# Synchronisation of the gate activation stage in a hand-scheduled AdaLN, selective-scan and FFN kernel

A Trainium2 kernel in raw Bass, reviewed for correctness before it was run.

## The reference

~~~python
import numpy as np
import jax
import jax.numpy as jnp
def _softmax(x, axis=-1):
    return jax.nn.softmax(x, axis=axis)
def _gelu(x):
    return jax.nn.gelu(x, approximate=True)
def _silu(x):
    return jax.nn.silu(x)
def _sigmoid(x):
    return jax.nn.sigmoid(x)
def _layernorm(x, axis=-1, eps=1e-05):
    m = jnp.mean(x, axis=axis, keepdims=True)
    v = jnp.var(x, axis=axis, keepdims=True)
    return (x - m) / jnp.sqrt(v + eps)
def _scatter_add(tgt, idx, src, axis=0):
    return tgt.at[idx].add(src)
def _segment_sum(src, seg, n):
    return jax.ops.segment_sum(src, seg, n)
kernel_name = 'mk_adaln_d1_jaxref_r8_edb1f9'
def setup_inputs(seed: int=0):
    np.random.seed(seed)
    _w = jnp.asarray
    def _L0_attn_setup():
        import jax, jax.numpy as jnp
        import numpy as np
        D_INNER = 256
        D_STATE = 16
        DT_RANK = 128
        def _selective_ssm(x, A_log, D_param, x_proj_w, dt_proj_w, dt_proj_b):
            B, L, D = x.shape
            N = D_STATE
            x_dbl = jnp.einsum('bld,ed->ble', x, x_proj_w)
            dt, B_in, C_in = jnp.split(x_dbl, [DT_RANK, DT_RANK + N], axis=-1)
            delta = jax.nn.softplus(jnp.einsum('blr,dr->bld', dt, dt_proj_w) + dt_proj_b)
            A = -jnp.exp(A_log)
            xT = jnp.transpose(x, (1, 0, 2))
            dT = jnp.transpose(delta, (1, 0, 2))
            BT = jnp.transpose(B_in, (1, 0, 2))
            CT = jnp.transpose(C_in, (1, 0, 2))
            def step(h, inp):
                x_t, dt_t, B_t, C_t = inp
                dA = jnp.exp(dt_t[..., None] * A[None])
                dBx = dt_t[..., None] * B_t[:, None, :] * x_t[..., None]
                h = dA * h + dBx
                y_t = jnp.einsum('bdn,bn->bd', h, C_t) + D_param * x_t
                return (h, y_t)
            h0 = jnp.zeros((B, D, N), dtype=x.dtype)
            _, ys = jax.lax.scan(step, h0, (xT, dT, BT, CT))
            return jnp.transpose(ys, (1, 0, 2))
        key = jax.random.key(seed)
        k = jax.random.split(key, 6)
        B, L = (4, 512)
        x = jax.random.normal(k[0], (B, L, D_INNER), dtype=jnp.float32)
        A_log = jnp.log(jnp.broadcast_to(jnp.arange(1, D_STATE + 1, dtype=jnp.float32)[None, :], (D_INNER, D_STATE)))
        D_param = jnp.ones((D_INNER,), dtype=jnp.float32)
        fan_in = D_INNER
        bound = 1.0 / np.sqrt(fan_in)
        x_proj_w = jax.random.uniform(k[1], (DT_RANK + 2 * D_STATE, D_INNER), minval=-bound, maxval=bound, dtype=jnp.float32)
        bound2 = 1.0 / np.sqrt(DT_RANK)
        dt_proj_w = jax.random.uniform(k[2], (D_INNER, DT_RANK), minval=-bound2, maxval=bound2, dtype=jnp.float32)
        dt_init = jnp.exp(jax.random.uniform(k[3], (D_INNER,), dtype=jnp.float32) * (np.log(0.1) - np.log(0.001)) + np.log(0.001))
        dt_proj_b = jnp.log(jnp.exp(dt_init) - 1.0)
        return {'x': x, 'A_log': A_log, 'D_param': D_param, 'x_proj_w': x_proj_w, 'dt_proj_w': dt_proj_w, 'dt_proj_b': dt_proj_b}
    _L0_attn_in = _L0_attn_setup()
    def _L0_ffn_setup():
        import jax, jax.numpy as jnp
        import numpy as np
        HIDDEN = 256
        INTER = 704
        B, S = (2, 256)
        def _ternary(key, shape):
            return jax.random.randint(key, shape, -1, 2).astype(jnp.float32)
        key = jax.random.key(seed)
        ks = jax.random.split(key, 7)
        x = jax.random.normal(ks[0], (B, S, HIDDEN), dtype=jnp.float32)
        gate_w = _ternary(ks[1], (INTER, HIDDEN))
        up_w = _ternary(ks[2], (INTER, HIDDEN))
        down_w = _ternary(ks[3], (HIDDEN, INTER))
        gate_s = jax.random.uniform(ks[4], (INTER,), minval=0.01, maxval=0.1, dtype=jnp.float32)
        up_s = jax.random.uniform(ks[5], (INTER,), minval=0.01, maxval=0.1, dtype=jnp.float32)
        down_s = jax.random.uniform(ks[6], (HIDDEN,), minval=0.01, maxval=0.1, dtype=jnp.float32)
        return {'x': x, 'gate_w': gate_w, 'up_w': up_w, 'down_w': down_w, 'gate_s': gate_s, 'up_s': up_s, 'down_s': down_s}
    _L0_ffn_in = _L0_ffn_setup()
    _L0_c = _w((lambda *s: np.random.randn(*s).astype(np.float32) * 0.05)(1, 256))
    _L0_wmod = _w((lambda *s: np.random.randn(*s).astype(np.float32) * 0.05)(256, 6 * 256) * 256 ** (-0.5))
    _d = {'L0_attn_x': _L0_attn_in['x'], 'L0_attn_A_log': _L0_attn_in['A_log'], 'L0_attn_D_param': _L0_attn_in['D_param'], 'L0_attn_x_proj_w': _L0_attn_in['x_proj_w'], 'L0_attn_dt_proj_w': _L0_attn_in['dt_proj_w'], 'L0_attn_dt_proj_b': _L0_attn_in['dt_proj_b'], 'L0_ffn_gate_w': _L0_ffn_in['gate_w'], 'L0_ffn_up_w': _L0_ffn_in['up_w'], 'L0_ffn_down_w': _L0_ffn_in['down_w'], 'L0_ffn_gate_s': _L0_ffn_in['gate_s'], 'L0_ffn_up_s': _L0_ffn_in['up_s'], 'L0_ffn_down_s': _L0_ffn_in['down_s'], 'L0_c': _L0_c, 'L0_wmod': _L0_wmod}
    _x0 = _d['L0_attn_x']
    _d['L0_attn_x'] = jax.random.normal(jax.random.fold_in(jax.random.key(seed), 1), (1, 2048, 256), dtype=_x0.dtype)
    del _x0
    return _d
def reference(L0_attn_x, L0_attn_A_log, L0_attn_D_param, L0_attn_x_proj_w, L0_attn_dt_proj_w, L0_attn_dt_proj_b, L0_ffn_gate_w, L0_ffn_up_w, L0_ffn_down_w, L0_ffn_gate_s, L0_ffn_up_s, L0_ffn_down_s, L0_c, L0_wmod):
    def _L0_attn_ref(x, A_log, D_param, x_proj_w, dt_proj_w, dt_proj_b):
        import jax, jax.numpy as jnp
        import numpy as np
        D_INNER = 256
        D_STATE = 16
        DT_RANK = 128
        def _selective_ssm(x, A_log, D_param, x_proj_w, dt_proj_w, dt_proj_b):
            B, L, D = x.shape
            N = D_STATE
            x_dbl = jnp.einsum('bld,ed->ble', x, x_proj_w)
            dt, B_in, C_in = jnp.split(x_dbl, [DT_RANK, DT_RANK + N], axis=-1)
            delta = jax.nn.softplus(jnp.einsum('blr,dr->bld', dt, dt_proj_w) + dt_proj_b)
            A = -jnp.exp(A_log)
            xT = jnp.transpose(x, (1, 0, 2))
            dT = jnp.transpose(delta, (1, 0, 2))
            BT = jnp.transpose(B_in, (1, 0, 2))
            CT = jnp.transpose(C_in, (1, 0, 2))
            def step(h, inp):
                x_t, dt_t, B_t, C_t = inp
                dA = jnp.exp(dt_t[..., None] * A[None])
                dBx = dt_t[..., None] * B_t[:, None, :] * x_t[..., None]
                h = dA * h + dBx
                y_t = jnp.einsum('bdn,bn->bd', h, C_t) + D_param * x_t
                return (h, y_t)
            h0 = jnp.zeros((B, D, N), dtype=x.dtype)
            _, ys = jax.lax.scan(step, h0, (xT, dT, BT, CT))
            return jnp.transpose(ys, (1, 0, 2))
        return _selective_ssm(x, A_log, D_param, x_proj_w, dt_proj_w, dt_proj_b)
    def _L0_ffn_ref(x, gate_w, up_w, down_w, gate_s, up_s, down_s):
        import jax, jax.numpy as jnp
        import numpy as np
        HIDDEN = 256
        INTER = 704
        B, S = (2, 256)
        def _ternary(key, shape):
            return jax.random.randint(key, shape, -1, 2).astype(jnp.float32)
        b, s, h = x.shape
        xf = x.reshape(b * s, h)
        g = jnp.einsum('th,ih->ti', xf, gate_w) * gate_s
        u = jnp.einsum('th,ih->ti', xf, up_w) * up_s
        hdn = jax.nn.silu(g) * u
        out = jnp.einsum('ti,hi->th', hdn, down_w) * down_s
        return out.reshape(b, s, -1)
    x = L0_attn_x
    mod = (_silu(L0_c) @ L0_wmod).reshape(L0_c.shape[0], 6, 1, -1)
    sa, ca, ga, sb, cb, gb = (mod[:, 0], mod[:, 1], mod[:, 2], mod[:, 3], mod[:, 4], mod[:, 5])
    ga = (2 * (ga >= 0) - 1) * jnp.maximum(jnp.abs(ga), 0.25)
    gb = (2 * (gb >= 0) - 1) * jnp.maximum(jnp.abs(gb), 0.25)
    h = _layernorm(x, axis=-1) * (1 + ca) + sa
    x = x + ga * _L0_attn_ref(h, L0_attn_A_log, L0_attn_D_param, L0_attn_x_proj_w, L0_attn_dt_proj_w, L0_attn_dt_proj_b)
    h = _layernorm(x, axis=-1) * (1 + cb) + sb
    x = x + gb * _L0_ffn_ref(h, L0_ffn_gate_w, L0_ffn_up_w, L0_ffn_down_w, L0_ffn_gate_s, L0_ffn_up_s, L0_ffn_down_s)
    return x
_drawn_inputs = setup_inputs
def setup_inputs(seed=0):
    import zlib
    import numpy as np
    out = dict(_drawn_inputs(seed))
    spreads = {'L0_attn_D_param': (1.0, 0.2)}
    factors = {}
    for name, (base, spread) in spreads.items():
        noise = np.random.default_rng([zlib.crc32(name.encode()), seed]).standard_normal(out[name].shape)
        drawn = base * np.exp(spread * noise) if base else spread * noise
        out[name] = jnp.asarray(drawn.astype(out[name].dtype))
    for name, factor in factors.items():
        out[name] = (out[name] * factor).astype(out[name].dtype)
    return out
~~~

## The kernel before

This version failed with a data race:

~~~text
RaceCondition: Single-core race (core 0)
READ(gates) without proper synchronization with prior op WRITE(gates) which is Activation instruction #111, but this READ is only synchronized with Activation instructions through #107.
Prior Instruction I-583 : ACT Activation wait:S[side_full2]>=11 out=[dt.float32@gates_set+2048:[[3072, 128], [1, 256]]] in=[dt.float32@side2_set:[[512, 128], [1, 256]], 0, dt.float32@pack_sb_set+40:[[49, 128], [1, 1]], 0] func=ActivationFunctionType.Copy  update:S[side_free2]++1
Current Instruction I-587 : ACT Activation out=[dt.float32@gates_set:[[3072, 128], [512, 5], [1, 256]]] in=[dt.float32@gates_set:[[3072, 128], [512, 5], [1, 256]], 0, 1, 0] func=ActivationFunctionType.Silu 
~~~

~~~python
import concourse.bass as bass
import concourse.mybir as mybir
from contextlib import ExitStack
F32 = mybir.dt.float32
ALU = mybir.AluOpType
ACT = mybir.ActivationFunctionType
P = 128
T = 2048
D = 256
HALVES = D // P
N = 16
R = 128
INTER = 704
FULL = INTER // P
REST = INTER - FULL * P
EPS = 1e-5
EXP_CAP = 1e17
CHUNK = [256, 512, 512, 512, 256]
NCH = len(CHUNK)
TOK0 = [sum(CHUNK[:c]) for c in range(NCH)]
NBLK = [s // P for s in CHUNK]
BLK0 = [t // P for t in TOK0]
NPAIR = [b // 2 for b in NBLK]
PAIR0 = [b // 2 for b in BLK0]
COL_ALOG = 0
COL_D = COL_ALOG + HALVES * N
COL_DTB = COL_D + HALVES
COL_GS = COL_DTB + HALVES
COL_US = COL_GS + FULL + 1
COL_C = COL_US + FULL
NPACK = COL_C + HALVES
PLAN = {
    "vector": {
        0: ["L hdn3", "L hdn4", "K stats"], 1: ["K nmr"], 2: ["F stats"], 3: ["L out0", "F nmr"], 5: ["L out1"],
        8: ["F cap"], 9: ["F delta"], 12: ["F dterm", "K hdn5"], 13: ["K hdn0"], 14: ["K hdn1"], 15: ["K hdn2"],
    },
    "gpsimd": {0: ["K rstd"], 2: ["F rstd"]},
    "scalar": {
        2: ["K xn"], 3: ["K h2", "K gate0"], 4: ["K gate1", "F xn"], 5: ["F hmod"],
        6: ["F dt", "K gate2"], 7: ["F bT"], 8: ["F exp"], 9: ["F ln", "K gate3"],
        11: ["F c", "K gate4", "K mixed", "K silu"],
    },
    "tensor": {
        0: ["L up4"], 1: ["L down0"], 2: ["L down1", "K h2T", "K gate0"], 3: ["L down2", "K gate1"],
        4: ["L down3", "F xT"], 5: ["F dt", "K gate2"], 6: ["F bT"], 7: ["F z"], 8: ["K gate3"],
        10: ["F c", "K gate4", "K mixed"], 11: ["F dterm"], 12: ["K up0"], 13: ["K up1"], 14: ["K up2"],
        15: ["K up3"],
    },
    "sync": {0: ["B 1"], 3: ["L out0"], 4: ["B 2"], 5: ["L out1"], 7: ["F bT"], 8: ["B 3"], 12: ["B 4"]},
}
FIRST_F = -1
LAST = NCH + 1
def side_tasks(engine, step, slot):
    for task in PLAN[engine].get(slot, []):
        kind, name = task.split(" ")
        chunk = {"F": step + 1, "K": step - 1, "L": step - 2}.get(kind, step)
        if 0 <= chunk < NCH:
            if name in ("down2", "down3", "out1") and NBLK[chunk] < 4:
                continue
            yield kind, name, chunk
def bank_uses():
    order = ["mod"]
    for step in range(FIRST_F, LAST + 1):
        for slot in range(N):
            for kind, name, c in side_tasks("tensor", step, slot):
                key = f"{kind} {name}".replace("L", "K")
                if key in ("F xT", "F z", "K h2T"):
                    order += [(key, c, h) for h in range(HALVES)]
                elif key == "F dterm":
                    order += [(key, c, q) for q in range(NPAIR[c])]
                elif name[:4] == "down":
                    blk = int(name[-1])
                    if blk % 2 == 0:
                        order.append(("K down", c, blk // 2))
                else:
                    order.append((key, c, 0))
        if step == FIRST_F:
            order.append("gb row")
    return {use: i for i, use in enumerate(order)}
def adaln_block(nc, x, wmod, pack, down_s, xprojT, dtprojT, gateT, upT, downT, out):
    USE = bank_uses()
    SIDE = 3
    RING_HT = 3
    RING_DRIVE = 3
    RING_B = 2
    GROUP = 4
    MAXC = max(CHUNK)
    ctx = ExitStack()
    with ctx:
        def sb(name, shape):
            return ctx.enter_context(nc.sbuf_tensor(name, shape, F32))
        def bank(name):
            return ctx.enter_context(nc.psum_tensor(name, [P, 512], F32))
        def sem(name):
            return ctx.enter_context(nc.semaphore(name))
        wmod_sb = sb("wmod_sb", [P, HALVES, 6 * D])
        pack_sb = sb("pack_sb", [P, NPACK])
        xproj_sb = sb("xproj_sb", [P, HALVES, R + 2 * N])
        dtproj_sb = sb("dtproj_sb", [P, D])
        gate_sb = sb("gate_sb", [P, HALVES, INTER])
        up_sb = sb("up_sb", [P, HALVES, INTER])
        mixed_sb = sb("mixed_sb", [P, HALVES, 2 * REST])
        down_sb = sb("down_sb", [P, FULL + 1, D])
        gbds = sb("gbds", [P, D])
        ident = sb("ident", [P, P])
        A = sb("A", [P, HALVES * N])
        sigc = sb("sigc", [P, HALVES])
        silc = sb("silc", [P, HALVES])
        silc_wide = sb("silc_wide", [P, HALVES, P])
        mod = sb("mod", [P, 12])
        sgn = sb("sgn", [P, HALVES])
        ga = sb("ga", [P, HALVES])
        gaD = sb("gaD", [P, HALVES])
        diag_gaD = sb("diag_gaD", [P, HALVES, P])
        row_sgn = sb("row_sgn", [P, D])
        row_abs = sb("row_abs", [P, D])
        minus_half = sb("minus_half", [P, 4])
        resid = sb("resid", [P, T // P, D])
        stats = {k: sb(f"stats_{k}", [P, 4, 6]) for k in "FK"}
        meanvar = {k: sb(f"meanvar_{k}", [P, 4, 2]) for k in "FK"}
        vareps = {k: sb(f"vareps_{k}", [P, 4]) for k in "FK"}
        rstd = {k: sb(f"rstd_{k}", [P, 4]) for k in "FK"}
        nmr = {k: sb(f"nmr_{k}", [P, 4]) for k in "FK"}
        xn = {k: sb(f"xn_{k}", [P, 4, D]) for k in "FK"}
        hmod = sb("hmod", [P, HALVES, MAXC])
        dt_sb = sb("dt_sb", [P, MAXC])
        bT_sb = sb("bT_sb", [N, MAXC])
        C_sb = sb("C_sb", [P, 2, 4, N])
        splus = sb("splus", [P, HALVES, MAXC])
        delta = sb("delta", [P, 2, HALVES, MAXC])
        u = sb("u", [P, 2, HALVES, MAXC])
        brow = [sb(f"brow{i}", [P, GROUP, MAXC]) for i in range(RING_B)]
        drive = [sb(f"drive{i}", [P, HALVES, MAXC]) for i in range(RING_DRIVE)]
        state = sb("state", [P, N, HALVES, MAXC])
        h2 = sb("h2", [P, HALVES, MAXC])
        gates = sb("gates", [P, FULL + 1, MAXC])
        up5 = sb("up5", [P, MAXC])
        bT_dram = nc.dram_tensor("bT_dram", (N, T), F32, kind="Internal").ap()
        decay = [bank(f"decay{i}") for i in range(2)]
        stateT = [bank(f"stateT{i}") for i in range(RING_HT)]
        side = [bank(f"side{i}") for i in range(SIDE)]
        x_loaded = [sem(f"x_loaded{c}") for c in range(NCH)]
        pack_loaded = sem("pack_loaded")
        wmod_loaded = sem("wmod_loaded")
        proj_loaded = sem("proj_loaded")
        ffn_loaded = sem("ffn_loaded")
        down_loaded = sem("down_loaded")
        ident_ready = sem("ident_ready")
        minus_half_ready = sem("minus_half_ready")
        expc_ready = sem("expc_ready")
        silc_steps = sem("silc_steps")
        A_exp_ready = sem("A_exp_ready")
        A_ready = sem("A_ready")
        mod_steps = sem("mod_steps")
        clamp_steps = sem("clamp_steps")
        down_scaled = sem("down_scaled")
        side_full = [sem(f"side_full{i}") for i in range(SIDE)]
        side_free = [sem(f"side_free{i}") for i in range(SIDE)]
        decay_ready = sem("decay_ready")
        drive_ready = sem("drive_ready")
        scan_done = sem("scan_done")
        stateT_ready = sem("stateT_ready")
        acc_done = sem("acc_done")
        brow_loaded = [sem(f"brow_loaded{i}") for i in range(RING_B)]
        bT_stored = sem("bT_stored")
        stats_ready = {k: sem(f"stats_ready_{k}") for k in "FK"}
        meanvar_ready = {k: sem(f"meanvar_ready_{k}") for k in "FK"}
        vareps_ready = {k: sem(f"vareps_ready_{k}") for k in "FK"}
        rstd_ready = {k: sem(f"rstd_ready_{k}") for k in "FK"}
        nmr_ready = {k: sem(f"nmr_ready_{k}") for k in "FK"}
        xn_ready = {k: sem(f"xn_ready_{k}") for k in "FK"}
        spexp_ready = sem("spexp_ready")
        spcap_ready = sem("spcap_ready")
        spln_ready = sem("spln_ready")
        u_ready = sem("u_ready")
        silu_ready = sem("silu_ready")
        hdn5_ready = sem("hdn5_ready")
        out_stored = sem("out_stored")
        def upto_scan(c, n, h):
            return (c * N + n) * HALVES + h + 1
        def upto_drive(c, n):
            return c * N + n + 1
        def pair_no(c, n, q):
            return PAIR0[c] * N + n * NPAIR[c] + q
        def upto_acc(c, n, b):
            return BLK0[c] * N + n * NBLK[c] + b + 1
        def last_of_pair(number):
            return 2 * (number + 1)
        def side_bank(use):
            return side[USE[use] % SIDE], USE[use] % SIDE, USE[use] // SIDE
        def emptied(use):
            return side_free[USE[use] % SIDE], USE[use] // SIDE + 1
        block = ctx.enter_context(nc.Block())
        steps = range(FIRST_F, LAST + 1)
        x_dram = x.rearrange("(b p) d -> p b d", p=P)
        out_dram = out.rearrange("(b p) d -> p b d", p=P)
        @block.sync
        def _(sp):
            def load_x(c):
                b0, b1 = BLK0[c], BLK0[c] + NBLK[c]
                sp.dma_start(resid[:, b0:b1, :], x_dram[:, b0:b1, :]).then_inc(x_loaded[c], 16)
            def load_brow(group):
                c, g = divmod(group, N // GROUP)
                if g == 0:
                    sp.wait_ge(bT_stored, 16 * (c + 1))
                if group >= RING_B:
                    sp.wait_ge(drive_ready, GROUP * (group - RING_B + 1))
                rows = bT_dram[g * GROUP:(g + 1) * GROUP, TOK0[c]:TOK0[c] + CHUNK[c]]
                sp.dma_start(brow[group % RING_B][:, :, 0:CHUNK[c]], rows.partition_broadcast(P))\
                  .then_inc(brow_loaded[group % RING_B], 16)
            load_x(0)
            sp.dma_start(xproj_sb[:, :, :], xprojT.rearrange("(k p) e -> p k e", p=P)).then_inc(proj_loaded, 16)
            sp.dma_start(dtproj_sb[:, :], dtprojT).then_inc(proj_loaded, 16)
            for c in range(1, NCH):
                load_x(c)
            for step in steps:
                for slot in range(N):
                    for kind, name, c in side_tasks("sync", step, slot):
                        if kind == "B" and 0 <= step < NCH:
                            g = int(name)
                            if g < N // GROUP:
                                load_brow(step * (N // GROUP) + g)
                            elif step + 1 < NCH:
                                load_brow((step + 1) * (N // GROUP))
                        elif kind == "F":
                            sp.wait_ge(*emptied(("F bT", c, 0)))
                            sp.dma_start(bT_dram[:, TOK0[c]:TOK0[c] + CHUNK[c]], bT_sb[:, 0:CHUNK[c]])\
                              .then_inc(bT_stored, 16)
                        elif kind == "L":
                            q = int(name[-1])
                            sp.wait_ge(*emptied(("K down", c, q)))
                            b = BLK0[c] + 2 * q
                            sp.dma_start(out_dram[:, b:b + 2, :], resid[:, b:b + 2, :]).then_inc(out_stored, 16)
                if step == FIRST_F:
                    load_brow(0)
            sp.wait_ge(out_stored, 16 * sum(NPAIR))
        @block.gpsimd
        def _(pool):
            nc.gpsimd.memset(ident[:, :], 0.0).then_inc(ident_ready, 1)
            nc.gpsimd.memset(minus_half[:, :], -0.5).then_inc(minus_half_ready, 1)
            pool.wait_ge(ident_ready, 1)
            nc.gpsimd.affine_select(out=ident[:, :], in_=ident[:, :], compare_op=ALU.not_equal, fill=1.0,
                                    base=0, pattern=[[-1, P]], channel_multiplier=1).then_inc(ident_ready, 1)
            pool.wait_ge(minus_half_ready, 1)
            def side_work(kind, name, c):
                nb = NBLK[c]
                if name == "rstd":
                    pool.wait_ge(meanvar_ready[kind], c + 1)
                    nc.gpsimd.tensor_scalar(vareps[kind][:, 0:nb], meanvar[kind][:, 0:nb, 1], EPS, 1.0,
                                            ALU.add, ALU.mult).then_inc(vareps_ready[kind], 1)
                    pool.wait_ge(vareps_ready[kind], c + 1)
                    nc.gpsimd.tensor_tensor(rstd[kind][:, 0:nb], vareps[kind][:, 0:nb], minus_half[:, 0:nb],
                                            ALU.pow).then_inc(rstd_ready[kind], 1)
            for step in steps:
                if step == 0:
                    pool.wait_ge(down_loaded, 48)
                    pool.wait_ge(mod_steps, 5)
                    nc.gpsimd.tensor_tensor(down_sb[:, 0:FULL, :], down_sb[:, 0:FULL, :],
                                            gbds[:, :].unsqueeze(1).to_broadcast([P, FULL, D]),
                                            ALU.mult).then_inc(down_scaled, 1)
                    pool.wait_ge(down_scaled, 1)
                    nc.gpsimd.tensor_tensor(down_sb[REST:P, FULL, :], down_sb[REST:P, FULL, :],
                                            gbds[REST:P, :], ALU.mult).then_inc(down_scaled, 1)
                    pool.wait_ge(down_scaled, 2)
                for n in range(N):
                    if 0 <= step < NCH:
                        c, S, j = step, CHUNK[step], step * N + n
                        if n == 0:
                            pool.wait_ge(u_ready, c + 1)
                        if n % GROUP == 0:
                            group = j // GROUP
                            pool.wait_ge(brow_loaded[group % RING_B], 16 * (group // RING_B + 1))
                        if j >= RING_DRIVE:
                            pool.wait_ge(scan_done, HALVES * (j - RING_DRIVE + 1))
                        b = brow[(j // GROUP) % RING_B][:, n % GROUP, 0:S]
                        nc.gpsimd.tensor_tensor(drive[j % RING_DRIVE][:, :, 0:S], u[:, c % 2, :, 0:S],
                                                b.unsqueeze(1).to_broadcast([P, HALVES, S]),
                                                ALU.mult).then_inc(drive_ready, 1)
                    for task in side_tasks("gpsimd", step, n):
                        side_work(*task)
        @block.scalar
        def _(act):
            act.dma_start(pack_sb[:, :], pack).then_inc(pack_loaded, 16)
            wmod_v = wmod.rearrange("(k p) e -> p k e", p=P)
            act.dma_start(wmod_sb[:, :, 0:3 * D], wmod_v[:, :, 0:3 * D]).then_inc(wmod_loaded, 16)
            act.dma_start(wmod_sb[:, :, 3 * D:], wmod_v[:, :, 3 * D:]).then_inc(wmod_loaded, 16)
            act.dma_start(gate_sb[:, :, :], gateT.rearrange("(k p) i -> p k i", p=P)).then_inc(ffn_loaded, 16)
            act.dma_start(up_sb[:, :, :], upT.rearrange("(k p) i -> p k i", p=P)).then_inc(ffn_loaded, 16)
            for w, at in ((gateT, 0), (upT, REST)):
                act.dma_start(mixed_sb[:, :, at:at + REST],
                              w.rearrange("(k p) i -> p k i", p=P)[:, :, FULL * P:]).then_inc(ffn_loaded, 16)
            act.dma_start(gbds[:, :], down_s.partition_broadcast(P)).then_inc(down_loaded, 16)
            act.dma_start(down_sb[:, 0:FULL, :],
                          downT[0:FULL * P, :].rearrange("(j p) d -> p j d", p=P)).then_inc(down_loaded, 16)
            act.dma_start(down_sb[REST:P, FULL, :], downT[FULL * P:, :]).then_inc(down_loaded, 16)
            nc.scalar.preload_act_table_set("natural_log_exp_and_others")
            act.wait_ge(pack_loaded, 16)
            nc.scalar.activation(sigc[:, :], pack_sb[:, COL_C:COL_C + HALVES], ACT.Exp, scale=-1.0)\
              .then_inc(expc_ready, 1)
            nc.scalar.activation(A[:, :], pack_sb[:, COL_ALOG:COL_ALOG + HALVES * N], ACT.Exp)\
              .then_inc(A_exp_ready, 1)
            def side_work(kind, name, c):
                S, nb = CHUNK[c], NBLK[c]
                if name == "xn":
                    act.wait_ge(nmr_ready[kind], c + 1)
                    for b in range(nb):
                        ins = nc.scalar.activation(xn[kind][:, b, :], resid[:, BLK0[c] + b, :], ACT.Identity,
                                                   scale=rstd[kind][:, b:b + 1], bias=nmr[kind][:, b:b + 1])
                    ins.then_inc(xn_ready[kind], 1)
                elif name in ("hmod", "h2"):
                    if name == "hmod":
                        to, key, at = hmod, "F xT", 0
                        act.wait_ge(mod_steps, 2)
                        if c:
                            act.wait_ge(u_ready, c)
                            act.wait_ge(*emptied(("F dterm", c - 1, NPAIR[c - 1] - 1)))
                    else:
                        to, key, at = h2, "K h2T", 6
                    for h in range(HALVES):
                        src, i, k = side_bank((key, c, h))
                        act.wait_ge(side_full[i], k + 1)
                        nc.scalar.activation(to[:, h, 0:S], src[:, 0:S], ACT.Identity,
                                             scale=mod[:, at + 2 + h:at + 3 + h],
                                             bias=mod[:, at + h:at + h + 1]).then_inc(side_free[i], 1)
                elif kind == "F" and name in ("dt", "bT", "c"):
                    src, i, k = side_bank((f"F {name}", c, 0))
                    if name == "bT" and c:
                        act.wait_ge(bT_stored, 16 * c)
                    act.wait_ge(side_full[i], k + 1)
                    if name == "dt":
                        to, src = dt_sb[:, 0:S], src[:, 0:S]
                    elif name == "bT":
                        to, src = bT_sb[:, 0:S], src[0:N, 0:S]
                    else:
                        to, src = C_sb[:, c % 2, 0:nb, :], \
                            src[:, 0:nb * N].rearrange("p (b n) -> p b n", n=N)
                    nc.scalar.activation(to, src, ACT.Copy).then_inc(side_free[i], 1)
                elif name == "exp":
                    if c:
                        act.wait_ge(*emptied(("F z", c - 1, HALVES - 1)))
                    for h in range(HALVES):
                        src, i, k = side_bank(("F z", c, h))
                        act.wait_ge(side_full[i], k + 1)
                        nc.scalar.activation(splus[:, h, 0:S], src[:, 0:S], ACT.Exp,
                                             bias=pack_sb[:, COL_DTB + h:COL_DTB + h + 1]).then_inc(spexp_ready, 1)
                elif name == "ln":
                    act.wait_ge(spcap_ready, c + 1)
                    nc.scalar.activation(splus[:, :, 0:S], splus[:, :, 0:S], ACT.Ln, bias=1.0)\
                      .then_inc(spln_ready, 1)
                elif name[:4] == "gate":
                    j = int(name[4:])
                    src, i, k = side_bank((f"K {name}", c, 0))
                    act.wait_ge(side_full[i], k + 1)
                    nc.scalar.activation(gates[:, j, 0:S], src[:, 0:S], ACT.Copy,
                                         scale=pack_sb[:, COL_GS + j:COL_GS + j + 1]).then_inc(side_free[i], 1)
                elif name == "mixed":
                    src, i, k = side_bank(("K mixed", c, 0))
                    act.wait_ge(side_full[i], k + 1)
                    nc.scalar.activation(gates[REST:P, FULL, 0:S], src[0:REST, 0:S], ACT.Copy,
                                         scale=pack_sb[0:REST, COL_GS + FULL:COL_GS + FULL + 1])
                    nc.scalar.activation(up5[REST:P, 0:S], src[REST:P, 0:S], ACT.Copy,
                                         scale=pack_sb[REST:P, COL_GS + FULL:COL_GS + FULL + 1])\
                      .then_inc(side_free[i], 1)
                elif name == "silu":
                    nc.scalar.activation(gates[:, 0:FULL, 0:S], gates[:, 0:FULL, 0:S], ACT.Silu)
                    nc.scalar.activation(gates[REST:P, FULL, 0:S], gates[REST:P, FULL, 0:S], ACT.Silu)\
                      .then_inc(silu_ready, 1)
                    nc.scalar.preload_act_table_set("natural_log_exp_and_others")
            for step in steps:
                if step == 0:
                    act.wait_ge(A_ready, 1)
                for n in range(N):
                    if 0 <= step < NCH:
                        c, S = step, CHUNK[step]
                        if n == 0:
                            act.wait_ge(*emptied(("F z", c, HALVES - 1)))
                        for h in range(HALVES):
                            i = upto_scan(c, n, h) - 1
                            if i >= 2:
                                act.wait_ge(scan_done, i - 1)
                            nc.scalar.activation(decay[i % 2][:, 0:S], delta[:, c % 2, h, 0:S], ACT.Exp,
                                                 scale=A[:, h * N + n:h * N + n + 1]).then_inc(decay_ready, 1)
                    for task in side_tasks("scalar", step, n):
                        side_work(*task)
        @block.vector
        def _(dve):
            dve.wait_ge(expc_ready, 1)
            nc.vector.tensor_scalar(sigc[:, :], sigc[:, :], 1.0, None, ALU.add).then_inc(silc_steps, 1)
            dve.wait_ge(silc_steps, 1)
            nc.vector.reciprocal(sigc[:, :], sigc[:, :]).then_inc(silc_steps, 1)
            dve.wait_ge(silc_steps, 2)
            nc.vector.tensor_tensor(silc[:, :], sigc[:, :], pack_sb[:, COL_C:COL_C + HALVES], ALU.mult)\
              .then_inc(silc_steps, 1)
            dve.wait_ge(silc_steps, 3)
            nc.vector.tensor_copy(silc_wide[:, :, :], silc[:, :].unsqueeze(2).to_broadcast([P, HALVES, P]))\
              .then_inc(silc_steps, 1)
            dve.wait_ge(A_exp_ready, 1)
            nc.vector.tensor_scalar(A[:, :], A[:, :], -1.0, None, ALU.mult).then_inc(A_ready, 1)
            def ln_stats(kind, c):
                for b in range(NBLK[c]):
                    ins = nc.vector.bn_stats(stats[kind][:, b, :], resid[:, BLK0[c] + b, :])
                ins.then_inc(stats_ready[kind], 1)
                dve.wait_ge(stats_ready[kind], c + 1)
                for b in range(NBLK[c]):
                    ins = nc.vector.bn_aggr(meanvar[kind][:, b, :], stats[kind][:, b, :])
                ins.then_inc(meanvar_ready[kind], 1)
            def side_work(kind, name, c):
                S, nb = CHUNK[c], NBLK[c]
                if name == "stats":
                    if kind == "F":
                        dve.wait_ge(x_loaded[c], 16)
                    else:
                        dve.wait_ge(acc_done, upto_acc(c, N - 1, nb - 1))
                    ln_stats(kind, c)
                elif name == "nmr":
                    dve.wait_ge(rstd_ready[kind], c + 1)
                    nc.vector.scalar_tensor_tensor(nmr[kind][:, 0:nb], meanvar[kind][:, 0:nb, 0], -1.0,
                                                   rstd[kind][:, 0:nb], ALU.mult, ALU.mult)\
                      .then_inc(nmr_ready[kind], 1)
                elif name == "cap":
                    dve.wait_ge(spexp_ready, HALVES * (c + 1))
                    nc.vector.tensor_scalar(splus[:, :, 0:S], splus[:, :, 0:S], EXP_CAP, None, ALU.min)\
                      .then_inc(spcap_ready, 1)
                elif name == "delta":
                    dve.wait_ge(spln_ready, c + 1)
                    for h in range(HALVES):
                        src, i, k = side_bank(("F z", c, h))
                        dve.wait_ge(side_full[i], k + 1)
                        nc.vector.scalar_tensor_tensor(delta[:, c % 2, h, 0:S], src[:, 0:S],
                                                       pack_sb[:, COL_DTB + h:COL_DTB + h + 1],
                                                       splus[:, h, 0:S], ALU.add, ALU.max)\
                          .then_inc(side_free[i], 1)
                    dve.wait_ge(side_free[i], k + 1)
                    dve.wait_ge(*emptied(("F xT", c, HALVES - 1)))
                    for h in range(HALVES):
                        ins = nc.vector.scalar_tensor_tensor(u[:, c % 2, h, 0:S], delta[:, c % 2, h, 0:S],
                                                             ga[:, h:h + 1], hmod[:, h, 0:S],
                                                             ALU.mult, ALU.mult)
                    ins.then_inc(u_ready, 1)
                elif name == "dterm":
                    for q in range(NPAIR[c]):
                        src, i, k = side_bank(("F dterm", c, q))
                        dve.wait_ge(side_full[i], k + 1)
                        b = BLK0[c] + 2 * q
                        nc.vector.tensor_tensor(resid[:, b:b + 2, :], resid[:, b:b + 2, :],
                                                src[:, :].rearrange("p (b d) -> p b d", b=2), ALU.add)\
                          .then_inc(side_free[i], 1)
                elif name == "hdn5":
                    dve.wait_ge(silu_ready, c + 1)
                    dve.wait_ge(*emptied(("K mixed", c, 0)))
                    g = gates[REST:P, FULL, 0:CHUNK[c]]
                    nc.vector.tensor_tensor(g, g, up5[REST:P, 0:CHUNK[c]], ALU.mult).then_inc(hdn5_ready, 1)
                elif name[:3] == "hdn":
                    j = int(name[3:])
                    src, i, k = side_bank((f"K up{j}", c, 0))
                    dve.wait_ge(silu_ready, c + 1)
                    dve.wait_ge(side_full[i], k + 1)
                    nc.vector.scalar_tensor_tensor(gates[:, j, 0:S], src[:, 0:S],
                                                   pack_sb[:, COL_US + j:COL_US + j + 1], gates[:, j, 0:S],
                                                   ALU.mult, ALU.mult).then_inc(side_free[i], 1)
                elif name[:3] == "out":
                    q = int(name[3:])
                    src, i, k = side_bank(("K down", c, q))
                    dve.wait_ge(side_full[i], k + 1)
                    b = BLK0[c] + 2 * q
                    nc.vector.tensor_tensor(resid[:, b:b + 2, :], resid[:, b:b + 2, :],
                                            src[:, :].rearrange("p (b d) -> p b d", b=2), ALU.add)\
                      .then_inc(side_free[i], 1)
            def add_state(c, n):
                for b in range(NBLK[c]):
                    number = pair_no(c, n, b // 2)
                    if b % 2 == 0:
                        dve.wait_ge(stateT_ready, number + 1)
                    if n:
                        dve.wait_ge(acc_done, upto_acc(c, n - 1, b))
                    elif b == 0:
                        dve.wait_ge(*emptied(("F c", c, 0)))
                        dve.wait_ge(*emptied(("F dterm", c, NPAIR[c] - 1)))
                    row = resid[:, BLK0[c] + b, :]
                    nc.vector.scalar_tensor_tensor(row, stateT[number % RING_HT][:, (b % 2) * D:(b % 2 + 1) * D],
                                                   C_sb[:, c % 2, b, n:n + 1], row, ALU.mult, ALU.add)\
                      .then_inc(acc_done, 1)
            clamp_count = [0]
            def clamp_gate(sign, to, gate, read=None):
                def link(ins):
                    clamp_count[0] += 1
                    ins.then_inc(clamp_steps, 1)
                    dve.wait_ge(clamp_steps, clamp_count[0])
                link(nc.vector.tensor_scalar(sign[:, :], gate, 0.0, 2.0, ALU.is_ge, ALU.mult))
                link(nc.vector.tensor_scalar(sign[:, :], sign[:, :], -1.0, None, ALU.add))
                link(nc.vector.tensor_tensor(to[:, :], gate, sign[:, :], ALU.mult))
                ins = nc.vector.scalar_tensor_tensor(to[:, :], to[:, :], 0.25, sign[:, :], ALU.max, ALU.mult)
                if read is None:
                    link(ins)
                else:
                    ins.then_inc(read, 1)
                    dve.wait_ge(*emptied("gb row"))
            def setup_mod():
                src, i, k = side_bank("mod")
                dve.wait_ge(side_full[i], k + 1)
                nc.vector.tensor_copy(mod[:, :], src[:, 0:12]).then_inc(side_free[i], 1)
                dve.wait_ge(side_free[i], k + 1)
                nc.vector.tensor_scalar(mod[:, 2:4], mod[:, 2:4], 1.0, None, ALU.add).then_inc(mod_steps, 1)
                nc.vector.tensor_scalar(mod[:, 8:10], mod[:, 8:10], 1.0, None, ALU.add).then_inc(mod_steps, 1)
                clamp_gate(sgn, ga, mod[:, 4:6])
                nc.vector.tensor_tensor(gaD[:, :], ga[:, :], pack_sb[:, COL_D:COL_D + HALVES], ALU.mult)\
                  .then_inc(mod_steps, 1)
                dve.wait_ge(mod_steps, 3)
                dve.wait_ge(ident_ready, 2)
                for h in range(HALVES):
                    ins = nc.vector.tensor_scalar(diag_gaD[:, h, :], ident[:, :], gaD[:, h:h + 1], None, ALU.mult)
                ins.then_inc(mod_steps, 1)
            def setup_gb():
                src, i, k = side_bank("gb row")
                dve.wait_ge(side_full[i], k + 1)
                clamp_gate(row_sgn, row_abs, src[:, 0:D], side_free[i])
                dve.wait_ge(down_loaded, 48)
                nc.vector.tensor_tensor(gbds[:, :], gbds[:, :], row_abs[:, :], ALU.mult).then_inc(mod_steps, 1)
            for step in steps:
                for n in range(N):
                    if 0 <= step < NCH:
                        c, S = step, CHUNK[step]
                        for h in range(HALVES):
                            i = upto_scan(c, n, h) - 1
                            dve.wait_ge(decay_ready, i + 1)
                            if h == 0:
                                dve.wait_ge(drive_ready, upto_drive(c, n))
                            before = state[:, n, h, CHUNK[c - 1] - 1:CHUNK[c - 1]] if c else 0.0
                            nc.vector.tensor_tensor_scan(state[:, n, h, 0:S], decay[i % 2][:, 0:S],
                                                         drive[(c * N + n) % RING_DRIVE][:, h, 0:S], before,
                                                         ALU.mult, ALU.add).then_inc(scan_done, 1)
                        if n:
                            add_state(c, n - 1)
                        elif c:
                            add_state(c - 1, N - 1)
                    elif step == NCH and n == 0:
                        add_state(NCH - 1, N - 1)
                    for task in side_tasks("vector", step, n):
                        side_work(*task)
                    if step == FIRST_F and n == 3:
                        setup_mod()
                if step == FIRST_F:
                    setup_gb()
        @block.tensor
        def _(pe):
            def take(use):
                to, i, k = side_bank(use)
                if k:
                    pe.wait_ge(side_free[i], k)
                return to, side_full[i]
            pe.wait_ge(wmod_loaded, 32)
            pe.wait_ge(silc_steps, 4)
            to, full = take("mod")
            for col in range(12):
                for k in range(HALVES):
                    ins = nc.tensor.matmul(to[:, col:col + 1], wmod_sb[:, k, col * P:(col + 1) * P],
                                           silc[:, k:k + 1], start=k == 0, stop=k == HALVES - 1)
            ins.then_inc(full, 1)
            pe.wait_ge(ident_ready, 2)
            def product(use, S, M, weights, data):
                to, full = take(use)
                for k in range(HALVES):
                    ins = nc.tensor.matmul(to[0:M, 0:S], weights(k), data(k), start=k == 0, stop=k == HALVES - 1)
                ins.then_inc(full, 1)
            def side_work(kind, name, c):
                S, nb = CHUNK[c], NBLK[c]
                if name in ("xT", "h2T"):
                    pe.wait_ge(xn_ready[kind], c + 1)
                    for h in range(HALVES):
                        to, full = take((f"{kind} {name}", c, h))
                        for b in range(nb):
                            ins = nc.tensor.transpose(to[:, b * P:(b + 1) * P],
                                                      xn[kind][:, b, h * P:(h + 1) * P], ident[:, :])
                        ins.then_inc(full, 1)
                elif name == "dt":
                    pe.wait_ge(proj_loaded, 32)
                    pe.wait_ge(*emptied(("F xT", c, HALVES - 1)))
                    product(("F dt", c, 0), S, R, lambda k: xproj_sb[:, k, 0:R], lambda k: hmod[:, k, 0:S])
                elif name == "bT":
                    product(("F bT", c, 0), S, N, lambda k: xproj_sb[:, k, R:R + N], lambda k: hmod[:, k, 0:S])
                elif name == "c":
                    to, full = take(("F c", c, 0))
                    for b in range(nb):
                        for k in range(HALVES):
                            ins = nc.tensor.matmul(to[:, b * N:(b + 1) * N], hmod[:, k, b * P:(b + 1) * P],
                                                   xproj_sb[:, k, R + N:R + 2 * N],
                                                   start=k == 0, stop=k == HALVES - 1)
                    ins.then_inc(full, 1)
                elif name == "z":
                    pe.wait_ge(*emptied(("F dt", c, 0)))
                    for h in range(HALVES):
                        to, full = take(("F z", c, h))
                        nc.tensor.matmul(to[:, 0:S], dtproj_sb[:, h * P:(h + 1) * P], dt_sb[:, 0:S],
                                         start=True, stop=True).then_inc(full, 1)
                elif name == "dterm":
                    pe.wait_ge(mod_steps, 4)
                    for q in range(NPAIR[c]):
                        to, full = take(("F dterm", c, q))
                        for b in range(2):
                            for h in range(HALVES):
                                ins = nc.tensor.matmul(to[:, b * D + h * P:b * D + (h + 1) * P],
                                                       hmod[:, h, (2 * q + b) * P:(2 * q + b + 1) * P],
                                                       diag_gaD[:, h, :], start=True, stop=True)
                        ins.then_inc(full, 1)
                elif name[:4] == "gate" or name[:2] == "up":
                    w, j = (gate_sb, int(name[4:])) if name[0] == "g" else (up_sb, int(name[2:]))
                    pe.wait_ge(ffn_loaded, 64)
                    pe.wait_ge(*emptied(("K h2T", c, HALVES - 1)))
                    product((f"K {name}", c, 0), S, P, lambda k: w[:, k, j * P:(j + 1) * P],
                            lambda k: h2[:, k, 0:S])
                elif name == "mixed":
                    product(("K mixed", c, 0), S, P, lambda k: mixed_sb[:, k, :], lambda k: h2[:, k, 0:S])
                elif name[:4] == "down":
                    b = int(name[4:])
                    if b == 0:
                        pe.wait_ge(down_scaled, 2)
                        pe.wait_ge(*emptied((f"K up{FULL - 1}", c, 0)))
                        pe.wait_ge(hdn5_ready, c + 1)
                    to, i, k = side_bank(("K down", c, b // 2))
                    if b % 2 == 0 and k:
                        pe.wait_ge(side_free[i], k)
                    rows = slice(b * P, (b + 1) * P)
                    to = to[:, (b % 2) * D:(b % 2 + 1) * D]
                    for j in range(FULL):
                        nc.tensor.matmul(to, gates[:, j, rows], down_sb[:, j, :], start=j == 0, stop=False)
                    ins = nc.tensor.matmul(to, gates[REST:P, FULL, rows], down_sb[REST:P, FULL, :],
                                           start=False, stop=True)
                    if b % 2:
                        ins.then_inc(side_full[i], 1)
            for step in steps:
                for n in range(N):
                    if 0 <= step < NCH:
                        c = step
                        pe.wait_ge(scan_done, upto_scan(c, n, HALVES - 1))
                        for q in range(NPAIR[c]):
                            number = pair_no(c, n, q)
                            if number >= RING_HT:
                                pe.wait_ge(acc_done, last_of_pair(number - RING_HT))
                            to = stateT[number % RING_HT]
                            for b in range(2):
                                for h in range(HALVES):
                                    ins = nc.tensor.transpose(
                                        to[:, b * D + h * P:b * D + (h + 1) * P],
                                        state[:, n, h, (2 * q + b) * P:(2 * q + b + 1) * P], ident[:, :])
                            ins.then_inc(stateT_ready, 1)
                    for task in side_tasks("tensor", step, n):
                        side_work(*task)
                if step == FIRST_F:
                    to, full = take("gb row")
                    for k in range(HALVES):
                        ins = nc.tensor.matmul(to[:, 0:D], silc_wide[:, k, :], wmod_sb[:, k, 5 * D:6 * D],
                                               start=k == 0, stop=k == HALVES - 1)
                    ins.then_inc(full, 1)
def kernel(L0_attn_x, L0_attn_A_log, L0_attn_D_param, L0_attn_x_proj_w, L0_attn_dt_proj_w, L0_attn_dt_proj_b,
           L0_ffn_gate_w, L0_ffn_up_w, L0_ffn_down_w, L0_ffn_gate_s, L0_ffn_up_s, L0_ffn_down_s, L0_c, L0_wmod):
    import numpy as np
    import concourse.bacc as bacc
    from concourse.bass_utils import run_bass_kernel_spmd
    def cols(v):
        return np.asarray(v).reshape(-1, P).T
    gate_s, up_s = np.asarray(L0_ffn_gate_s), np.asarray(L0_ffn_up_s)
    whole = FULL * P
    pack = np.concatenate([
        np.asarray(L0_attn_A_log).reshape(HALVES, P, N).transpose(1, 0, 2).reshape(P, HALVES * N),
        cols(L0_attn_D_param), cols(L0_attn_dt_proj_b),
        cols(gate_s[:whole]), np.concatenate([gate_s[whole:], up_s[whole:]])[:, None], cols(up_s[:whole]),
        cols(np.asarray(L0_c)[0]),
    ], axis=1)
    arrays = {
        "x": np.asarray(L0_attn_x)[0],
        "wmod": np.asarray(L0_wmod),
        "pack": pack,
        "down_s": np.asarray(L0_ffn_down_s),
        "xprojT": np.asarray(L0_attn_x_proj_w).T,
        "dtprojT": np.asarray(L0_attn_dt_proj_w).T,
        "gateT": np.asarray(L0_ffn_gate_w).T,
        "upT": np.asarray(L0_ffn_up_w).T,
        "downT": np.asarray(L0_ffn_down_w).T,
    }
    arrays = {k: np.ascontiguousarray(v) for k, v in arrays.items()}
    nc = bacc.Bacc("TRN2", target_bir_lowering=False, num_devices=1)
    args = [nc.dram_tensor(f"in_{k}", v.shape, mybir.dt.from_np(v.dtype), kind="ExternalInput").ap()
            for k, v in arrays.items()]
    out = nc.dram_tensor("out_0", (T, D), F32, kind="ExternalOutput").ap()
    adaln_block(nc, *args, out)
    r = run_bass_kernel_spmd(nc, [{f"in_{k}": v for k, v in arrays.items()}], core_ids=[0])
    return r.results[0]["out_0"].reshape(1, T, D)
~~~

## The change

The Silu pass on ScalarE reads, in place, the `gates` tiles that earlier ScalarE copies moved out of PSUM, and the race detector reported that nothing ordered one of those copies, Activation #111, before it. The change makes the `silu` task wait until all five gate banks and the mixed bank of the chunk have been released. Each release is the completion increment of the copy that wrote the tile or, for the mixed bank, of the copy that follows it on ScalarE, so existing semaphores and counts are reused. The rest of the five-chunk software pipeline stays as it was.

~~~diff
--- before.py
+++ after.py
@@ -361,8 +361,11 @@
                     nc.scalar.activation(up5[REST:P, 0:S], src[REST:P, 0:S], ACT.Copy,
                                          scale=pack_sb[REST:P, COL_GS + FULL:COL_GS + FULL + 1])\
                       .then_inc(side_free[i], 1)
                 elif name == "silu":
+                    for j in range(FULL):
+                        act.wait_ge(*emptied((f"K gate{j}", c, 0)))
+                    act.wait_ge(*emptied(("K mixed", c, 0)))
                     nc.scalar.activation(gates[:, 0:FULL, 0:S], gates[:, 0:FULL, 0:S], ACT.Silu)
                     nc.scalar.activation(gates[REST:P, FULL, 0:S], gates[REST:P, FULL, 0:S], ACT.Silu)\
                       .then_inc(silu_ready, 1)
                     nc.scalar.preload_act_table_set("natural_log_exp_and_others")
~~~

## The check

The check is the build for the chip, then a run in the instruction-level simulator with its race detector on. The run must end, and the outputs must be finite and agree with the reference within bounds. The ways it can end:

A. it passes
B. a data race: two accesses to the same memory (SBUF, PSUM or DRAM) that nothing orders, a PSUM bank conflict among them
C. a semaphore race: a wait that different increments can meet, or an increment or clear that is not ordered with a wait and can change what the wait sees
D. deadlock or hang: instructions wait on each other for ever, whether the build finds the cycle, the simulator stops, or the run times out
E. NaN or inf turns up in an output or on the way
F. wrong values: finite, but they differ from the reference by more than the check allows
G. a read of memory that was never written or still holds another tile's data, or an access out of bounds
H. the build refuses the kernel: no space, an operand or instruction that the hardware rules do not allow, or a check of the builder such as low-precision accumulation
I. the chip stops the program with an error

## The review, before the run

**The new waits.** `emptied((f"K gate{j}", c, 0))` is `side_free[i] >= USE // SIDE + 1`, and the matching increment comes from ScalarE's own gate copy. Those copies sit in slots 3, 4, 6, 9 and 11, all ahead of `K silu` in ScalarE order, so the waits cannot deadlock. The first mixed copy has no increment, but the second follows it on ScalarE and carries one. The detector's "through #107" shows that an increment on a compute instruction covers earlier compute instructions of the same engine. The reported race is closed.

**Semaphore counts.** Each bank use adds exactly one to `side_full` and one to `side_free`. `take` waits for the previous release, so value k+1 belongs to one use only. No ambiguous wait was found.

**Readers after Silu.** `hdn0`–`hdn5` wait on `silu_ready`, which is on the second Silu and covers the first. `hdn5` also waits for the mixed bank, which covers `up5`. `down0` waits for `K up4` to be emptied and for `hdn5_ready`, so every hdn product precedes the down matmuls. Safe.

**Reuse of `h2` and `xn`.** ScalarE rewrites `h2` only after `side_full` of the next `K h2T`, which TensorE issues after the previous chunk's `up4`. Safe.

**Reuse of `gates`: the place that deserves the least trust.** There is one buffer, `gates = sb("gates", [P, FULL + 1, MAXC])`. Kind `K` works on chunk step−1 and kind `L` on chunk step−2, so one step holds the down products of chunk c and the gate copies of chunk c+1.

- Step 2: chunk 0 has two blocks, so only `down0` and `down1` run. Both precede `K gate0` on TensorE. ScalarE's copy waits for `side_full` of `K gate0`, so the reads are finished. Safe.
- Step 3: chunk 1 has four blocks. TensorE's order is `2: ["L down1", "K h2T", "K gate0"], 3: ["L down2", "K gate1"], 4: ["L down3", "F xT"]`. ScalarE's slot 3 is `["K h2", "K gate0"]`. That copy writes `gates[:, 0, 0:512]` for chunk 2 after waiting only for `side_full` of `K gate0`. TensorE's `down2` comes later and reads `gates[:, 0, 256:384]`, which should still hold chunk 1's product.

**Looking for an accidental edge.** Number the bank uses of step 3: up4 = u, down(1,0) = u+1, h2T = u+2 and u+3, gate0 = u+4, down(1,1) = u+5. With three banks, `down2` waits for the release of u+2, an h2T half, and not for gate0. TensorE's slot-3 `scan_done` wait reaches ScalarE only through the n=3 Exp instructions, which precede the gate0 copy. In the other direction, ScalarE knows TensorE only through the gate0 matmul, which precedes `down2`. The copy and the `down2` read are therefore unordered, and the detector should object whichever comes first.

`down3` is worse. By slot 4 TensorE has waited, through `scan_done` and `decay_ready` for n=4, on ScalarE work after the gate0 copy. It therefore reads chunk 2's raw gate in columns 384:512. Values would also be wrong if the run went on, but the race at `down2` comes first.

**Progress up to step 3.** `K gate0` on TensorE needs ScalarE's slot-3 `h2` and VectorE's slot-3 `out0`. Between them they need slot-3 Exp and scan work, and `down1`, both halves of `K h2T` and the slot-2 transposes, which TensorE has already issued. The second half of `F xT` waits for `out1` in VectorE slot 5, which of TensorE's slot-4 work needs only the transposes and `down3`, issued before that wait. No cycle was found.

**PSUM groups.** Groups sharing a bank run one after another on disjoint columns, which fits the Trainium skill's PSUM page: a starting matmul clears written-bits, not data.

**Build, shapes and numerics.** The change adds only waits and no operand. The 64-partition remainder starts at partition 64 in both down operands. The softplus cap and Silu are untouched.

Chances: A 4%, B 88%, C 1%, D 2%, E 0.5%, F 3%, G 0.5%, H 0.5%, I 0.5%.

Forecast: B

## The result

The version failed with a data race.

~~~text
RaceCondition: Single-core race (core 0)
WRITE(gates) without proper synchronization with prior op READ(gates) which is PE instruction #577, but this WRITE is only synchronized with PE instructions through #568.
Prior Instruction I-3190 :  PE Matmult wait:S[side_free2]>=22 out=[dt.float32@side2_set:[[512, 128], [1, 256]]] in=[dt.float32@down_sb_set:[[1536, 128], [1, 256]], dt.float32@gates_set+256:[[3072, 128], [1, 128]]] start_tensor_calc=True stop_tensor_calc=False tile_size=(128, 128) tile_position=(0, 0) 
Current Instruction I-761 : ACT Activation wait:S[side_full1]>=23 out=[dt.float32@gates_set:[[3072, 128], [1, 512]]] in=[dt.float32@side1_set:[[512, 128], [1, 512]], 0, dt.float32@pack_sb_set+36:[[49, 128], [1, 1]], 0] func=ActivationFunctionType.Copy  update:S[side_free1]++1
  Fil
~~~

## The repair

A later version passed the same check. Against the failing version:

~~~diff
--- before.py
+++ after.py
@@ -93,7 +93,6 @@
             return ctx.enter_context(nc.psum_tensor(name, [P, 512], F32))
         def sem(name):
             return ctx.enter_context(nc.semaphore(name))
-        wmod_sb = sb("wmod_sb", [P, HALVES, 6 * D])
         pack_sb = sb("pack_sb", [P, NPACK])
         xproj_sb = sb("xproj_sb", [P, HALVES, R + 2 * N])
         dtproj_sb = sb("dtproj_sb", [P, D])
@@ -132,8 +131,9 @@
         brow = [sb(f"brow{i}", [P, GROUP, MAXC]) for i in range(RING_B)]
         drive = [sb(f"drive{i}", [P, HALVES, MAXC]) for i in range(RING_DRIVE)]
         state = sb("state", [P, N, HALVES, MAXC])
+        wmod_sb = state[:, N - 3:N, :, :].rearrange("p n h t -> p (n h t)").rearrange("p (k e) -> p k e", k=HALVES)
         h2 = sb("h2", [P, HALVES, MAXC])
-        gates = sb("gates", [P, FULL + 1, MAXC])
+        gates = sb("gates", [P, 2, FULL + 1, MAXC])
         up5 = sb("up5", [P, MAXC])
         bT_dram = nc.dram_tensor("bT_dram", (N, T), F32, kind="Internal").ap()
         decay = [bank(f"decay{i}") for i in range(2)]
@@ -351,12 +351,12 @@
                     j = int(name[4:])
                     src, i, k = side_bank((f"K {name}", c, 0))
                     act.wait_ge(side_full[i], k + 1)
-                    nc.scalar.activation(gates[:, j, 0:S], src[:, 0:S], ACT.Copy,
+                    nc.scalar.activation(gates[:, c % 2, j, 0:S], src[:, 0:S], ACT.Copy,
                                          scale=pack_sb[:, COL_GS + j:COL_GS + j + 1]).then_inc(side_free[i], 1)
                 elif name == "mixed":
                     src, i, k = side_bank(("K mixed", c, 0))
                     act.wait_ge(side_full[i], k + 1)
-                    nc.scalar.activation(gates[REST:P, FULL, 0:S], src[0:REST, 0:S], ACT.Copy,
+                    nc.scalar.activation(gates[REST:P, c % 2, FULL, 0:S], src[0:REST, 0:S], ACT.Copy,
                                          scale=pack_sb[0:REST, COL_GS + FULL:COL_GS + FULL + 1])
                     nc.scalar.activation(up5[REST:P, 0:S], src[REST:P, 0:S], ACT.Copy,
                                          scale=pack_sb[REST:P, COL_GS + FULL:COL_GS + FULL + 1])\
@@ -365,8 +365,8 @@
                     for j in range(FULL):
                         act.wait_ge(*emptied((f"K gate{j}", c, 0)))
                     act.wait_ge(*emptied(("K mixed", c, 0)))
-                    nc.scalar.activation(gates[:, 0:FULL, 0:S], gates[:, 0:FULL, 0:S], ACT.Silu)
-                    nc.scalar.activation(gates[REST:P, FULL, 0:S], gates[REST:P, FULL, 0:S], ACT.Silu)\
+                    nc.scalar.activation(gates[:, c % 2, 0:FULL, 0:S], gates[:, c % 2, 0:FULL, 0:S], ACT.Silu)
+                    nc.scalar.activation(gates[REST:P, c % 2, FULL, 0:S], gates[REST:P, c % 2, FULL, 0:S], ACT.Silu)\
                       .then_inc(silu_ready, 1)
                     nc.scalar.preload_act_table_set("natural_log_exp_and_others")
             for step in steps:
@@ -451,15 +451,15 @@
                 elif name == "hdn5":
                     dve.wait_ge(silu_ready, c + 1)
                     dve.wait_ge(*emptied(("K mixed", c, 0)))
-                    g = gates[REST:P, FULL, 0:CHUNK[c]]
+                    g = gates[REST:P, c % 2, FULL, 0:CHUNK[c]]
                     nc.vector.tensor_tensor(g, g, up5[REST:P, 0:CHUNK[c]], ALU.mult).then_inc(hdn5_ready, 1)
                 elif name[:3] == "hdn":
                     j = int(name[3:])
                     src, i, k = side_bank((f"K up{j}", c, 0))
                     dve.wait_ge(silu_ready, c + 1)
                     dve.wait_ge(side_full[i], k + 1)
-                    nc.vector.scalar_tensor_tensor(gates[:, j, 0:S], src[:, 0:S],
-                                                   pack_sb[:, COL_US + j:COL_US + j + 1], gates[:, j, 0:S],
+                    nc.vector.scalar_tensor_tensor(gates[:, c % 2, j, 0:S], src[:, 0:S],
+                                                   pack_sb[:, COL_US + j:COL_US + j + 1], gates[:, c % 2, j, 0:S],
                                                    ALU.mult, ALU.mult).then_inc(side_free[i], 1)
                 elif name[:3] == "out":
                     q = int(name[3:])
@@ -625,8 +625,8 @@
                     rows = slice(b * P, (b + 1) * P)
                     to = to[:, (b % 2) * D:(b % 2 + 1) * D]
                     for j in range(FULL):
-                        nc.tensor.matmul(to, gates[:, j, rows], down_sb[:, j, :], start=j == 0, stop=False)
-                    ins = nc.tensor.matmul(to, gates[REST:P, FULL, rows], down_sb[REST:P, FULL, :],
+                        nc.tensor.matmul(to, gates[:, c % 2, j, rows], down_sb[:, j, :], start=j == 0, stop=False)
+                    ins = nc.tensor.matmul(to, gates[REST:P, c % 2, FULL, rows], down_sb[REST:P, FULL, :],
                                            start=False, stop=True)
                     if b % 2:
                         ins.then_inc(side_full[i], 1)
~~~

## Which parts matter

Each of these was run through the same check:

- only the part of the repair at lines 135 to 136 (from `h2 = sb("h2", [P, HALVES, MAXC])`) of the failing version: was refused by the build ("AssertionError: ran out of SBUF while allocating tensor gates (dt.float32[128, 2, 6, 512]); need 24576B, have 21056B (base=208288, top=229344) /   line 689, in kernel: adaln_block(nc, *args, out) /   line 137, in adaln_block: gates = sb("gates", [P, 2, FULL + 1, MAXC])")
- only the part of the repair at lines 354 to 359 (from `nc.scalar.activation(gates[:, j, 0:S], src[:, 0:S], ACT.Copy,`) of the failing version: was refused by the build ("IndexError: too many indices for AP: access pattern is 3-dimensional, but 4 were indexed /   line 688, in kernel: adaln_block(nc, *args, out) /   line 281, in adaln_block: @block.scalar")
- only the part of the repair at lines 368 to 369 (from `nc.scalar.activation(gates[:, 0:FULL, 0:S], gates[:, 0:FULL, 0:S], ACT`) of the failing version: was refused by the build ("IndexError: too many indices for AP: access pattern is 3-dimensional, but 4 were indexed /   line 688, in kernel: adaln_block(nc, *args, out) /   line 281, in adaln_block: @block.scalar")
- only the part of the repair at lines 454 to 454 (from `g = gates[REST:P, FULL, 0:CHUNK[c]]`) of the failing version: was refused by the build ("IndexError: too many indices for AP: access pattern is 3-dimensional, but 4 were indexed /   line 688, in kernel: adaln_block(nc, *args, out) /   line 388, in adaln_block: @block.vector")
- only the part of the repair at lines 461 to 629 (from `nc.vector.scalar_tensor_tensor(gates[:, j, 0:S], src[:, 0:S],`) of the failing version: was refused by the build ("IndexError: too many indices for AP: access pattern is 3-dimensional, but 4 were indexed /   line 688, in kernel: adaln_block(nc, *args, out) /   line 388, in adaln_block: @block.vector")
- the repair without its part at lines 96 to 96 (from `wmod_sb = sb("wmod_sb", [P, HALVES, 6 * D])`) of the failing version: was refused by the build ("AssertionError: ran out of SBUF while allocating tensor gates (dt.float32[128, 2, 6, 512]); need 24576B, have 21056B (base=208288, top=229344) /   line 689, in kernel: adaln_block(nc, *args, out) /   line 137, in adaln_block: gates = sb("gates", [P, 2, FULL + 1, MAXC])")

## Why

`gates` is one buffer, `gates = sb("gates", [P, FULL + 1, MAXC])`, and two chunks use it within one step. Kind `L` runs the down products of chunk step−2, while kind `K` runs the gate copies of chunk step−1. The tensor plan puts them in the order `2: ["L down1", "K h2T", "K gate0"], 3: ["L down2", "K gate1"], 4: ["L down3", "F xT"]`. The scalar plan copies `K gate0` in slot 3.

The message decodes to that pair. `gates_set+256` is tile j=0, columns 256:384, the first matmul of a `down2`. `pack_sb_set+36` is `COL_GS`, so the writer is a `gate0` copy, 512 columns wide.

Counting `bank_uses()` gives 10 uses through step −1 (`mod` included), 9 in step 0, 21 in step 1 and 23 in step 2, so step 3 begins at use 63.
- `L up4` is 63, `K down` (chunk 1, pair 0) is 64, and the two halves of `K h2T` are 65 and 66.
- `K gate0` of chunk 2 is 67: bank 1, round 22, so the copy waits `side_full1>=23`.
- `K down` (chunk 1, pair 1) is 68: bank 2, round 22, so `down2` waits `side_free2>=22`.

Both waits are printed in the message. The wait of `down2` is met by the release of use 65, an h2T half, and says nothing about `gate0`.

The instruction numbers fit too. If #568 is the last `gate0` matmul, the slot-3 main work adds 2 pairs × 4 = 8 transposes, and the first `down2` matmul is #577. ScalarE's copy knows TensorE only through #568. In this run the read came first and the write followed without an edge.

The earlier step does not trip. Chunk 0 has two blocks, and its `down0` and `down1` both precede `K gate0` on TensorE.

The six waits added before Silu address a different pair: the gate copies and the Silu that reads them. That message is gone and the passing version keeps the waits. They do not touch this reuse.

The repair gives `gates` two halves indexed by `c % 2` in every writer and reader: the gate and mixed copies, Silu, `hdn*` and `down*`. This is a cure. The copies of chunk c+1 land in the other half. The copies of chunk c+2 wait for a `side_full` that TensorE raises after all down products of chunk c, so the reuse is ordered.

Doubling takes 24576 B where 21056 B remain. Placing `wmod_sb` over `state[:, N - 3:N]` (3 × 2 × 512 = 3072 elements, equal to 2 × 1536) frees 12288 B. That change has no part in the ordering; without it the build refuses. The overlay is itself safe by the code. VectorE's `setup_gb` waits for the `gb row` matmuls, TensorE's last readers of `wmod_sb`, before any scan writes `state`.

The partial runs agree. Each part of the `gates` change alone was refused by the build, for space or for indices, so none of them works alone.

A bare wait would not serve. In code order, ScalarE's `gate0` copy (slot 3) stands before its n=4 Exp. TensorE's `down3` (slot 4) stands after a `scan_done` wait that needs that Exp. If the copy waited for the bank that `down3` completes, the two would wait on each other (not run).

The run stopped at the race, so no values were compared.

## On a chip

Yes, by the code's own waits. TensorE reaches `down3` in slot 4 only after `scan_done` for n=4, which needs ScalarE's n=4 Exp, issued behind the slot-3 `gate0` copy on an engine the Trainium skill (PSUM page) describes as strict FIFO. `down3` of chunks 1 and 2, each followed by a 512-column chunk, therefore multiplies columns 384:512 of the next chunk's raw gate in tile j=0 and gives wrong numbers, while `down2` depends on timing; no run shows the values.

## The review in hindsight

The forecast and the named pair were right. The deciding step was to set the two plans side by side: TensorE's `3: ["L down2", "K gate1"]` comes after `K gate0` in slot 2, while ScalarE's slot-3 copy "writes `gates[:, 0, 0:512]` for chunk 2 after waiting only for `side_full` of `K gate0`". The review then looked for an accidental edge by numbering bank uses u to u+5. It found that `down2` waits on an h2T release and not on `gate0`; the printed `side_free2>=22` and `side_full1>=23` confirm this with u = 63. It also explained why step 2 is safe and placed the event in step 3.

It left out a further unordered pair: in slot 4, ScalarE's `gate1` copy against TensorE's `down3`. This did not affect the forecast.

## What to carry to other kernels

When a change silences one race on a buffer, list every other reader and writer of that buffer across overlapping pipeline stages, because the detector stops at its first finding. For a single buffer shared by two chunks in one step, compare the order of the last read on one engine with the semaphore that the next write on the other engine waits for. If the last read depends on work queued behind that write, a wait in front of the write cannot fix it. A second buffer can, but check that the reuse two chunks later is ordered and that the memory has room.
